# A change to a kernel

A Trainium2 kernel in raw Bass. Each change is traced through the code before it is run; then its result is given, and at the end why.

## The inputs

From the reference program:

~~~python
kernel_name = 'mk_early_fusion_d2_tok_img512_r4_2fc042'
~~~

The reference program's inputs, by name, type and shape:

~~~text
x: float32 [64, 3, 224, 224]
txt: float32 [64, 128, 128]
L0_tok_W: float32 [128, 2352]
L0_tok_b: float32 [128]
L0_tok_class_token: float32 [1, 128]
L0_tok_pos_embed: float32 [65, 128]
L0_attn_gamma: float32 [128]
L0_attn_w_qkv: float32 [128, 1536]
L0_attn_w_out: float32 [512, 128]
L0_ffn_Wr: float32 [128, 8]
L0_ffn_W1: float32 [8, 128, 512]
L0_ffn_b1: float32 [8, 512]
L0_ffn_W2: float32 [8, 512, 128]
L0_ffn_b2: float32 [8, 128]
L1_attn_phazor: complex64 [16, 32]
L1_attn_amplitude: float32 [16]
L1_attn_last_conv_init: complex64 [16, 32, 32]
L1_attn_wq_w: float32 [512, 128]
L1_attn_wq_b: float32 [512]
L1_attn_wk_w: float32 [512, 128]
L1_attn_wk_b: float32 [512]
L1_attn_wv_w: float32 [512, 128]
L1_attn_wv_b: float32 [512]
L1_attn_wout_w: float32 [128, 512]
L1_attn_wout_b: float32 [128]
L1_ffn_gate_w: float32 [8, 128]
L1_ffn_gate_b: float32 [8]
L1_ffn_sw1: float32 [2, 512, 128]
L1_ffn_sb1: float32 [2, 512]
L1_ffn_sw2: float32 [2, 128, 512]
L1_ffn_sb2: float32 [2, 128]
L1_ffn_rw1: float32 [8, 512, 128]
L1_ffn_rb1: float32 [8, 512]
L1_ffn_rw2: float32 [8, 128, 512]
L1_ffn_rb2: float32 [8, 128]
~~~

## The kernel

This version passes the check below. Parts that the changes do not touch are left out, as marked.

~~~python
from contextlib import ExitStack
# ... lines 2 to 7 stand in the diff
AX = mybir.AxisListType
ds = bass.ds
P = 128
B, SEQ = 64, 193
PATCHES, TXT = 64, 128
T = B * SEQ
PAIR = 2 * SEQ
NP = B // 2
KROWS, KCH = 112, 21
TOKW = 512
F = 512
FC = F // P
CAP = 1024
# ... lines 21 to 31 stand in the diff
            self.ratio = sb("ratio", PAIR)
        self.mean_ready, self.centred, self.squared, self.var_ready, self.logged, self.scaled, \
            self.normed = (sem(n) for n in ("mean_ready", "centred", "squared", "var_ready",
                                            "logged", "scaled", "normed"))
        if rms:
            self.inverse, self.ratio_ready, self.ratio_logged, self.logs_added = (
                sem(n) for n in ("inverse", "ratio_ready", "ratio_logged", "logs_added"))
def norm_tensor(nc, pe, n, i, h, averager, bank):
    nc.tensor.matmul(bank[:, 0:PAIR], averager[:, :], h[:, ds(i * PAIR, PAIR)],
                     start=True, stop=True).then_inc(n.mean_ready, 1)
    pe.wait_ge(n.squared, i + 1)
    nc.tensor.matmul(bank[:, 0:PAIR], averager[:, :], n.square[:, :],
                     start=True, stop=True).then_inc(n.var_ready, 1)
def norm_scalar(nc, act, n, i, eps):
    act.wait_ge(n.centred, i + 1)
    nc.scalar.activation(n.square[:, :], n.centred_x[:, :], ACT.Square).then_inc(n.squared, 1)
    act.wait_ge(n.var_ready, i + 1)
# ... lines 49 to 57 left out
def norm_vector(nc, dve, n, i, h, gain=None):
    dve.wait_ge(n.mean_ready, i + 1)
    nc.vector.tensor_tensor(n.centred_x[:, :], h[:, ds(i * PAIR, PAIR)], n.bank[:, 0:PAIR],
                            ALU.subtract).then_inc(n.centred, 1)
    if n.rms:
        dve.wait_ge(n.inverse, i + 1)
        nc.vector.scalar_tensor_tensor(n.ratio[:, :], n.bank[:, 0:PAIR], float(P), n.ratio[:, :],
                                       ALU.mult, ALU.mult).then_inc(n.ratio_ready, 1)
        dve.wait_ge(n.ratio_ready, 2 * i + 1)
        nc.vector.tensor_scalar_max(n.ratio[:, :], n.ratio[:, :], 1e-16).then_inc(n.ratio_ready, 1)
        dve.wait_ge(n.ratio_logged, i + 1)
        nc.vector.tensor_tensor(n.log_var[:, :], n.log_var[:, :], n.scale[:, :],
                                ALU.add).then_inc(n.logs_added, 1)
    dve.wait_ge(n.scaled, i + 1)
    dve.wait_ge(n.centred, i + 1)
    if gain is None:
        nc.vector.tensor_tensor(n.xn[:, :], n.centred_x[:, :], n.scale[:, :], ALU.mult).then_inc(n.normed, 1)
    else:
        nc.vector.scalar_tensor_tensor(n.xn[:, :], n.centred_x[:, :], gain[:, :], n.scale[:, :],
                                       ALU.mult, ALU.mult).then_inc(n.normed, 1)
# ... lines 78 to 84 stand in the diff
        pos = sb("emb_pos", [P, PATCHES + 1])
        cls = sb("emb_cls", [P, 1])
        bank = [ctx.enter_context(nc.psum_tensor(f"emb_ps{k}", [P, TOKW], F32)) for k in range(2)]
        w_in, small_in, text_in = sem("emb_w_in"), sem("emb_small_in"), sem("emb_text_in")
        patch_in = [sem(f"emb_patch_in{k}") for k in range(2)]
        summed, placed, cls_row = sem("emb_summed"), sem("emb_placed"), sem("emb_cls_row")
# ... lines 91 to 93 left out
        block = ctx.enter_context(nc.Block())
        @block.sync
        def _(sp):
            sp.dma_start(w[:, :, :], a["tok_w"]).then_inc(w_in, 16)
            for k in range(2):
                sp.dma_start(patch[k][:, :, :], a["patches"][k]).then_inc(patch_in[k], 16)
            for k in range(2, steps):
                sp.wait_ge(summed, k - 1)
                sp.dma_start(patch[k % 2][:, :, :], a["patches"][k]).then_inc(patch_in[k % 2], 16)
        @block.scalar
        def _(act):
            act.dma_start(bias[:, :], a["tok_b"]).then_inc(small_in, 16)
            act.dma_start(pos[:, :], a["pos"]).then_inc(small_in, 16)
            act.dma_start(cls[:, :], a["cls"]).then_inc(small_in, 16)
            act.dma_start(hv[:, :, PATCHES + 1:SEQ], a["txt"]).then_inc(text_in, 16)
            act.wait_ge(text_in, 16)
        @block.tensor
        def _(pe):
            pe.wait_ge(w_in, 16)
            for k in range(steps):
                pe.wait_ge(patch_in[k % 2], 16 * (k // 2 + 1))
                if k >= 2:
                    pe.wait_ge(placed, k - 1)
                for c in range(KCH):
                    last = nc.tensor.matmul(bank[k % 2][:, :], w[:, c, :], patch[k % 2][:, c, :],
                                            start=(c == 0), stop=(c == KCH - 1))
                last.then_inc(summed, 1)
        @block.vector
        def _(dve):
            dve.wait_ge(small_in, 48)
            nc.vector.tensor_scalar(cls[:, :], cls[:, :], pos[:, 0:1], None, ALU.mult).then_inc(cls_row, 1)
            dve.wait_ge(cls_row, 1)
            nc.vector.tensor_copy(hv[:, :, 0:1], cls[:, :].unsqueeze(1).to_broadcast([P, B, 1]))
            for k in range(steps):
                dve.wait_ge(summed, k + 1)
                nc.vector.scalar_tensor_tensor(
                    hv[:, k * per:(k + 1) * per, 1:PATCHES + 1],
                    bank[k % 2][:, :].rearrange("p (b s) -> p b s", s=PATCHES), bias[:, :],
                    pos[:, 1:PATCHES + 1].unsqueeze(1).to_broadcast([P, per, PATCHES]),
                    ALU.add, ALU.mult).then_inc(placed, 1)
HEADS0 = 8
GROUPS0 = HEADS0
def rotary_attention(nc, h, a, averager, eps, ident):
# ... lines 137 to 143 stand in the diff
        wo = sb("wo", [P, J, P])
        gain = sb("gain", [P, 1])
        trig = sb("trig", [P, 2, 2, SEQ])
        part = [sb(f"part{k}", [P, 2, PAIR]) for k in range(2)]
        q = [sb(f"q{j}", [P, PAIR]) for j in range(J)]
        kz = [sb(f"kz{j}", [P, 2, PAIR]) for j in range(J)]
        v = [[sb(f"v{b}{m}", [P, F]) for m in range(2)] for b in range(2)]
# ... lines 151 to 154 left out
        total = sb("total", [P, 2, 2, 2])
        inv = sb("inv", [P, 2, 2, 2])
        bank = [ctx.enter_context(nc.psum_tensor(f"ra_ps{k}", [P, 512], F32)) for k in range(8)]
# ... lines 158 to 160 left out
        n.bank = misc
        consts_in, zeroed, gained = sem("consts_in"), sem("zeroed"), sem("gained")
        pair_done = sem("pair_done")
# ... lines 164 to 167 left out
        transposed, t_copied0, t_copied1, weighted, o_copied, out_summed = (
            sem(x) for x in ("transposed", "t_copied0", "t_copied1", "weighted", "o_copied", "out_summed"))
        rows = (P, REST)
        block = ctx.enter_context(nc.Block())
        @block.sync
        def _(sp):
            for dst, src in ((wqk[:, :, :, :], a["wqk"]), (wv[:, :], a["wv0"]), (wo[:, :, :], a["wo0"]),
                             (gain[:, :], a["gamma"]), (trig[:, :, :, :], a["rope"])):
                sp.dma_start(dst, src).then_inc(consts_in, 16)
# ... lines 177 to 316 left out
        def _(dve):
# ... lines 318 to 322 left out
            with dve.Fori(0, NP) as i:
# ... lines 324 to 335 left out
                for step in range(GROUPS0 + 2):
# ... lines 337 to 347 left out
                    if 0 <= g < GROUPS0:
# ... lines 349 to 351 left out
                        for m in range(2):
                            nc.vector.reciprocal(inv[:rows[m], g % 2, m, :],
                                                 total[:rows[m], g % 2, m, :]).then_inc(inverted, 1)
                    g = step - 2
                    if 0 <= g < GROUPS0:
                        dve.wait_ge(transposed, 8 * i + g + 1)
                        if g >= 2:
                            dve.wait_ge(weighted, 8 * i + g - 1)
                        nc.vector.tensor_copy(prob_t[g % 2][:, 0, :, :], tp[0][:, 0:PAIR].rearrange(
                            "p (s n) -> p s n", s=2)).then_inc(t_copied0, 1)
# ... lines 362 to 428 stand in the diff
        bits = sb("bits", [P, 32], I32)
        col = lambda k, dt=F32: sb(k, [P, 1], dt)
        mx, negm, tot, rinv, cnt, need, offset = (col(k) for k in ("mx", "negm", "tot", "rinv", "cnt", "need", "offset"))
        cur, cand, mask, flip, thr = (col(k, I32) for k in ("cur", "cand", "mask", "flip", "thr"))
        mrow = sb("mrow", [1, P])
        m8 = sb("m8", [1, E])
        one = sb("one", [1, 1])
        ps = [ctx.enter_context(nc.psum_tensor(f"et_ps{k}", [P, 512], F32)) for k in range(2)]
        loaded, vec, ten, sca, stored = (sem(k) for k in ("loaded", "vec", "ten", "sca", "stored"))
        counted, spread, kept = sem("counted"), sem("spread"), sem("kept")
        link = sem("link")
        block = ctx.enter_context(nc.Block())
        @block.sync
        def _(sp):
            sp.dma_start(x[:, :], logits_d.rearrange("e (g t) -> (e g) t", g=G)).then_inc(loaded, 16)
            for dst, src in ((same[:, :], a["same"]), (before[:, :], a["before"]), (bits[:, :], a["bits"])):
                sp.dma_start(dst, src).then_inc(loaded, 16)
            sp.wait_ge(vec, 5)
            sp.dma_start(weights_d.rearrange("e (g t) -> (e g) t", g=G), cum[:, :]).then_inc(stored, 16)
            sp.wait_ge(stored, 16)
# ... lines 449 to 465 left out
        def _(act):
            act.wait_ge(vec, 3)
            nc.scalar.activation(ex[:, :], x[:, :], ACT.Exp, bias=negm[:, :], accum_out=tot[:, :]).then_inc(sca, 1)
        @block.vector
        def _(dve):
# ... lines 471 to 513 left out
            V.tensor_scalar(need[:, :], ps[1][:, 0:1], -1.0, float(CAP), ALU.mult, ALU.add).then_inc(link, 1)
            dve.wait_ge(link, base + 5)
            V.tensor_tensor_scan(cum[:, :], eq[:, :], eq[:, :], 0.0, ALU.add, ALU.max).then_inc(vec, 1)
# ... lines 517 to 520 left out
            V.scalar_tensor_tensor(cum[:, :], cum[:, :], offset[:, :], eq[:, :], ALU.add, ALU.subtract).then_inc(link, 1)
            dve.wait_ge(link, base + 7)
            V.scalar_tensor_tensor(cum[:, :], cum[:, :], need[:, :], eq[:, :], ALU.is_lt, ALU.mult).then_inc(link, 1)
            dve.wait_ge(link, base + 8)
# ... lines 525 to 637 stand in the diff
            sem(k) for k in ("loaded", "shifted", "exped", "link", "ready", "stored"))
        block = ctx.enter_context(nc.Block())
        of = lambda d: bass.AP(d.tensor, 0, [[SEQ, B], [T, E], [1, SEQ]])
        @block.sync
        def _(sp):
            sp.dma_start(x[:, :, :], of(logits_d)).then_inc(loaded, 16)
            sp.wait_ge(ready, 1)
            sp.dma_start(of(weights_d), ex[:, :, :]).then_inc(stored, 16)
            sp.wait_ge(stored, 16)
        @block.scalar
        def _(act):
            act.wait_ge(shifted, 1)
            nc.scalar.activation(ex[:, :, :], ex[:, :, :], ACT.Exp).then_inc(exped, 1)
        @block.vector
        def _(dve):
# ... lines 653 to 673 left out
            linked(V.reciprocal(inv[:, :], total[:, :]))
            linked(V.scalar_tensor_tensor(ex[:, :, :].rearrange("p e s -> p (e s)"),
                                          rank[:, :, :].rearrange("p e s -> p (e s)"), 2.0,
                                          ex[:, :, :].rearrange("p e s -> p (e s)"), ALU.is_lt, ALU.mult))
            V.tensor_tensor(ex[:, :, :], ex[:, :, :], per_expert(inv), ALU.mult).then_inc(ready, 1)
def phase_attention(nc, h, a, averager, eps, powers_d):
    H1, D1 = 16, 32
    J = H1 // 2
    KEYS = SEQ + VIRT
    rows = (P, REST + VIRT)
# ... lines 684 to 690 stand in the diff
        kz = sb("kz", [P, J, 2, 2, KEYS])
        v = [[sb(f"v{b}{m}", [P, F]) for m in range(2)] for b in range(2)]
        consts_in, stored, mask_in = sem("consts_in"), sem("stored"), sem("mask_in")
        with ExitStack() as ctx2:
            sb2 = lambda n, s: ctx2.enter_context(nc.sbuf_tensor("pb_" + n, s, F32))
# ... lines 696 to 704 left out
            link, rooted, sized, amp_exped, powers_ready = (
                sem(k) for k in ("link", "rooted", "sized", "amp_exped", "powers_ready"))
# ... lines 707 to 709 left out
            def _(sp):
# ... lines 711 to 719 left out
                W = 2 * SEQ
                for m, first, step, r0, r1 in ((0, ZERO, H1 * W - 1, 0, P), (1, ZERO - P, H1 * W - 1, 0, REST),
                                               (1, ZERO + 1, 0, REST, REST + VIRT)):
                    src = bass.AP(powers_d.tensor, first, [[step, r1 - r0], [W, H1], [1, SEQ]])
# ... lines 724 to 726 left out
            def _(act):
                act.wait_ge(consts_in, 80)
                nc.scalar.activation(amp[:, :], amp[:, :], ACT.Exp, scale=-1.0).then_inc(amp_exped, 1)
                act.wait_ge(sized, 1)
                nc.scalar.activation(size[:, :], size[:, :], ACT.Sqrt).then_inc(rooted, 1)
# ... lines 732 to 804 left out
        w_in, pair_done, projected, turned, v_summed, v_biased, scored, masked, weighted, y_copied, out_summed = (
            sem(k) for k in ("w_in", "pair_done", "projected", "turned", "v_summed", "v_biased", "scored",
                             "masked", "weighted", "y_copied", "out_summed"))
        block = ctx.enter_context(nc.Block())
        @block.sync
        def _(sp):
            for dst, src in ((wqk[:, :, :], a["wqk1"]), (wv[:, :], a["wv1"]), (wo[:, :, :], a["wo1"]),
                             (bqk[:, :], a["bqk1"]), (bv[:, :], a["bv1"]), (bo[:, :], a["bo1"])):
                sp.dma_start(dst, src).then_inc(w_in, 16)
# ... lines 814 to 867 left out
        def _(act):
            with act.Fori(0, NP) as i:
                act.wait_ge(pair_done, 1 + i)
                norm_scalar(nc, act, n, i, eps)
                for c in range(FC):
                    act.wait_ge(weighted, 16 * i + 4 * c + 4)
                    nc.scalar.activation(y[:, c, :], acc[c % 2][:, 0:PAIR], ACT.Copy).then_inc(y_copied, 1)
        @block.vector
        def _(dve):
# ... lines 877 to 879 left out
            with dve.Fori(0, NP) as i:
# ... lines 881 to 904 left out
                for g in range(GR):
                    j = g // 2
                    dve.wait_ge(scored, 16 * i + g + 1)
                    if g >= 3:
                        dve.wait_ge(weighted, 16 * i + g - 2)
                    for m in range(2):
                        nc.vector.tensor_tensor(
# ... lines 912 to 914 left out
                            ALU.mult).then_inc(masked, 1)
                dve.wait_ge(out_summed, i + 1)
                nc.vector.scalar_tensor_tensor(h[:, ds(i * PAIR, PAIR)], misc[:, 0:PAIR], bo[:, :],
                                               h[:, ds(i * PAIR, PAIR)], ALU.add, ALU.add).then_inc(pair_done, 1)
def program(nc, a, out):
    with ExitStack() as ctx:
        sb = lambda n, s: ctx.enter_context(nc.sbuf_tensor(n, s, F32))
        h = sb("stream", [P, T])
        averager, ident, eps = sb("averager", [P, P]), sb("identity", [P, P]), sb("epsilon", [P, 1])
# ... lines 924 to 932 stand in the diff
                sp.wait_ge(ident_in, 16)
            @block.vector
            def _(dve):
                nc.vector.memset(averager[:, :], 1.0 / P)
                nc.vector.memset(eps[:, :], LN_EPS)
# ... lines 938 to 950 stand in the diff
                @block.sync
                def _(sp):
                    sp.dma_start(h[:, :], a["h_init"]).then_inc(ident_in, 16)
                    sp.wait_ge(ident_in, 32)
# ... lines 955 to 958 left out
            def _(sp):
                sp.dma_start(out, h[:, :]).then_inc(out_stored, 16)
                sp.wait_ge(out_stored, 16)
STAGES = (0, 1, 2, 3, 4)
def _laid_out(np, x, txt, L0_tok_W, L0_tok_b, L0_tok_class_token, L0_tok_pos_embed, L0_attn_gamma,
# ... lines 964 to 982 left out
        for part in range(2):
# ... lines 984 to 987 left out
    d["wo0"] = c(L0_attn_w_out.reshape(4, P, P).transpose(1, 0, 2))
    d["gamma"] = c(L0_attn_gamma.reshape(P, 1))
# ... lines 990 to 993 left out
    cs = np.stack([np.cos(angle), sign * np.sin(angle)], axis=1).astype(np.float32)
    d["rope"] = c(np.stack([cs * np.float32(0.125), cs], axis=1))
    d["ident"] = np.eye(P, dtype=np.float32)
# ... lines 997 to 1009 stand in the diff
    part = np.arange(P)
    d["same"] = (part[:, None] // 16 == part[None, :] // 16).astype(np.float32)
    d["before"] = ((part[:, None] // 16 == part[None, :] // 16) & (part[:, None] < part[None, :])).astype(np.float32)
    bits = (np.uint32(1) << (31 - np.arange(32)).astype(np.uint32)).view(np.int32)
    d["bits"] = c(np.broadcast_to(bits, (P, 32)))
    rows = lambda t: c(np.broadcast_to(t.reshape(8, 2, 1, 32, -1), (8, 2, 2, 32, t.size // 512))
                       .transpose(1, 2, 3, 0, 4).reshape(P, 8, -1))
    d["phazor"] = rows(L1_attn_phazor.view(np.float32).reshape(512, 2))
    last = L1_attn_last_conv_init.view(np.float32).reshape(512, 32, 2)
# ... lines 1019 to 1043 left out
~~~

## The check

Each version is built for the chip and then run in the instruction-level simulator with its race detector on. The run must end, and the outputs must be finite and agree with the reference within bounds. A version can fail by a data race, a semaphore race, a deadlock, NaN or inf, wrong values, a read of memory that it has not written, or a refusal by the build. The simulator fills memory that was never written with NaN and refuses most reads of bytes that still belong to an earlier tile.

## Change 1, to the kernel above

~~~diff
--- before.py
+++ after.py
@@ -2,6 +2,7 @@
 import concourse.bass as bass
 from concourse import mybir
 F32 = mybir.dt.float32
+F32R = mybir.dt.float32r
 I32 = mybir.dt.int32
 ACT = mybir.ActivationFunctionType
 ALU = mybir.AluOpType
@@ -21,11 +22,21 @@
 REST = SEQ - P
 VIRT = 32
 LN_EPS = 1e-5
+def semaphores(ctx, nc, prefix=""):
+    held = []
+    def give_back():
+        nc.clear_and_free_semaphores(held)
+        nc.all_engine_barrier()
+    ctx.callback(give_back)
+    def sem(name):
+        held.append(nc.alloc_semaphore(prefix + name))
+        return held[-1]
+    return sem
 class Norm:
     def __init__(self, ctx, nc, tag, rms=False):
         self.rms = rms
         sb = lambda n, w: ctx.enter_context(nc.sbuf_tensor(f"{tag}_{n}", [P, w], F32))
-        sem = lambda n: ctx.enter_context(nc.semaphore(f"{tag}_{n}"))
+        sem = semaphores(ctx, nc, tag + "_")
         self.centred_x, self.square, self.log_var, self.scale, self.xn = (
             sb(n, PAIR) for n in ("centred", "square", "logvar", "scale", "xn"))
         if rms:
@@ -78,7 +89,7 @@
 def embed(nc, h, a):
     with ExitStack() as ctx:
         sb = lambda n, s: ctx.enter_context(nc.sbuf_tensor(n, s, F32))
-        sem = lambda n: ctx.enter_context(nc.semaphore(n))
+        sem = semaphores(ctx, nc)
         patch = [sb(f"emb_patch{k}", [KROWS, KCH, TOKW]) for k in range(2)]
         w = sb("emb_w", [KROWS, KCH, P])
         bias = sb("emb_bias", [P, 1])
@@ -137,7 +148,7 @@
     J = HEADS0 // 2
     with ExitStack() as ctx:
         sb = lambda n, s: ctx.enter_context(nc.sbuf_tensor("ra_" + n, s, F32))
-        sem = lambda n: ctx.enter_context(nc.semaphore("ra_" + n))
+        sem = semaphores(ctx, nc, "ra_")
         n = Norm(ctx, nc, "ra_n", rms=True)
         wqk = sb("wqk", [P, 2 * J, 2, P])
         wv = sb("wv", [P, F])
@@ -362,67 +373,140 @@
                 dve.wait_ge(out_summed, i + 1)
                 nc.vector.tensor_tensor(h[:, ds(i * PAIR, PAIR)], h[:, ds(i * PAIR, PAIR)], misc[:, 0:PAIR],
                                         ALU.add).then_inc(pair_done, 1)
-def router_logits(nc, h, averager, eps, tag, weight, gate_bias, logits_d):
-    E = 8
+def normalise(nc, h, averager, eps, tag, xn_d, gain_d=None, router=None):
+    K, E = 4, 8
+    rms = gain_d is not None
     with ExitStack() as ctx:
-        sem = lambda n: ctx.enter_context(nc.semaphore(tag + "_" + n))
-        n = Norm(ctx, nc, tag + "_n")
-        wr = ctx.enter_context(nc.sbuf_tensor(tag + "_wr", [P, E], F32))
-        bias = ctx.enter_context(nc.sbuf_tensor(tag + "_bias", [E, 1], F32))
-        out = ctx.enter_context(nc.sbuf_tensor(tag + "_out", [E, 2, PAIR], F32))
-        bank = [ctx.enter_context(nc.psum_tensor(f"{tag}_ps{k}", [P, 512], F32)) for k in range(2)]
-        n.bank = bank[0]
-        w_need = 16 if gate_bias is None else 32
-        w_in, summed, copied, stored, pair_done = (
-            sem(x) for x in ("w_in", "summed", "copied", "stored", "pair_done"))
+        sb = lambda n, s: ctx.enter_context(nc.sbuf_tensor(f"{tag}_{n}", s, F32))
+        sem = semaphores(ctx, nc, tag + "_")
+        centred, square, log_var, scale, xn = (sb(n, [P, K, PAIR]) for n in
+                                               ("centred", "square", "logvar", "scale", "xn"))
+        ratio = sb("ratio", [P, K, PAIR]) if rms else None
+        gain = sb("gain", [P, 1])
+        wr, bias, logits = sb("wr", [P, E]), sb("bias", [E, 1]), sb("logits", [E, K, PAIR])
+        bank = [ctx.enter_context(nc.psum_tensor(f"{tag}_ps{k}", [P, 512], F32)) for k in range(2 * K)]
+        consts_in, gained = sem("consts_in"), sem("gained")
+        mean_ready, centred_ready, squared, var_ready, logged, scaled, normed = (
+            sem(n) for n in ("mean_ready", "centred", "squared", "var_ready", "logged", "scaled", "normed"))
+        inverse, ratio_ready, ratio_logged, logs_added = (
+            sem(n) for n in ("inverse", "ratio_ready", "ratio_logged", "logs_added"))
+        stored = [sem(f"stored{k}") for k in range(K)]
+        summed, copied = sem("summed"), sem("copied")
+        logits_stored = [sem(f"logits_stored{k}") for k in range(K)]
+        consts = [(gain[:, :], gain_d)] if rms else []
+        if router:
+            weight_d, bias_d, logits_d = router
+            consts += [(wr[:, :], weight_d)] + ([(bias[:, :], bias_d)] if bias_d is not None else [])
         block = ctx.enter_context(nc.Block())
         @block.sync
         def _(sp):
-            sp.dma_start(wr[:, :], weight).then_inc(w_in, 16)
-            if gate_bias is not None:
-                sp.dma_start(bias[:, :], gate_bias).then_inc(w_in, 16)
-            with sp.Fori(0, NP // 2) as i2:
-                for k in range(2):
-                    sp.wait_ge(copied, 1 + 2 * i2 + k + 1)
-                    sp.dma_start(logits_d[:, ds((2 * i2 + k) * PAIR, PAIR)], out[:, k, :]).then_inc(stored, 16)
-            sp.wait_ge(stored, 1 + 16 * NP)
+            for dst, src in consts:
+                sp.dma_start(dst, src).then_inc(consts_in, 16)
+            with sp.Fori(0, NP // K) as n:
+                for k in range(K):
+                    sp.wait_ge(normed, K * n + k + 1)
+                    sp.dma_start(xn_d[:, ds((K * n + k) * PAIR, PAIR)], xn[:, k, :]).then_inc(stored[k], 16)
+                if router:
+                    for k in range(K):
+                        sp.wait_ge(copied, K * n + k + 2)
+                        sp.dma_start(logits_d[:, ds((K * n + k) * PAIR, PAIR)],
+                                     logits[:, k, :]).then_inc(logits_stored[k], 16)
+            for k in range(K):
+                sp.wait_ge(stored[k], 1 + 16 * (NP // K))
+                if router:
+                    sp.wait_ge(logits_stored[k], 1 + 16 * (NP // K))
         @block.tensor
         def _(pe):
-            pe.wait_ge(w_in, w_need)
-            with pe.Fori(0, NP) as i:
-                pe.wait_ge(n.normed, 1 + i)
-                norm_tensor(nc, pe, n, i, h, averager, bank[0])
-                pe.wait_ge(n.normed, 1 + i + 1)
-                pe.wait_ge(copied, 1 + i)
-                nc.tensor.matmul(bank[1][:E, 0:PAIR], wr[:, :], n.xn[:, :], start=True, stop=True).then_inc(summed, 1)
+            if consts:
+                pe.wait_ge(consts_in, 16 * len(consts))
+            with pe.Fori(0, NP // K) as n:
+                for k in range(K):
+                    pe.wait_ge(scaled, 1 + K * n)
+                    nc.tensor.matmul(bank[k][:, 0:PAIR], averager[:, :], h[:, ds((K * n + k) * PAIR, PAIR)],
+                                     start=True, stop=True).then_inc(mean_ready, 1)
+                for k in range(K):
+                    pe.wait_ge(squared, K * n + k + 1)
+                    nc.tensor.matmul(bank[k][:, 0:PAIR], averager[:, :], square[:, k, :],
+                                     start=True, stop=True).then_inc(var_ready, 1)
+                if router:
+                    for k in range(K):
+                        pe.wait_ge(normed, K * n + k + 1)
+                        pe.wait_ge(copied, 1 + K * n)
+                        nc.tensor.matmul(bank[K + k][:E, 0:PAIR], wr[:, :], xn[:, k, :],
+                                         start=True, stop=True).then_inc(summed, 1)
         @block.scalar
         def _(act):
-            with act.Fori(0, NP) as i:
-                act.wait_ge(n.normed, 1 + i)
-                norm_scalar(nc, act, n, i, eps)
+            act.sem_inc(scaled, 1)
+            with act.Fori(0, NP // K) as n:
+                for k in range(K):
+                    act.wait_ge(centred_ready, K * n + k + 1)
+                    nc.scalar.activation(square[:, k, :], centred[:, k, :], ACT.Square).then_inc(squared, 1)
+                for k in range(K):
+                    act.wait_ge(var_ready, K * n + k + 1)
+                    nc.scalar.activation(log_var[:, k, :], bank[k][:, 0:PAIR], ACT.Ln,
+                                         bias=eps[:, :]).then_inc(logged, 1)
+                    if rms:
+                        act.wait_ge(logged, K * n + k + 1)
+                        nc.scalar.activation(ratio[:, k, :], log_var[:, k, :], ACT.Exp, scale=-1.0).then_inc(inverse, 1)
+                if rms:
+                    for k in range(K):
+                        act.wait_ge(ratio_ready, 2 * (K * n + k) + 2)
+                        nc.scalar.activation(scale[:, k, :], ratio[:, k, :], ACT.Ln).then_inc(ratio_logged, 1)
+                for k in range(K):
+                    act.wait_ge(logged, K * n + k + 1)
+                    if rms:
+                        act.wait_ge(logs_added, K * n + k + 1)
+                    nc.scalar.activation(scale[:, k, :], log_var[:, k, :], ACT.Exp, scale=-0.5).then_inc(scaled, 1)
         @block.vector
         def _(dve):
-            dve.wait_ge(w_in, w_need)
-            for primed in (n.normed, copied, stored):
+            for primed in stored + logits_stored + [copied]:
                 dve.sem_inc(primed, 1)
-            with dve.Fori(0, NP // 2) as i2:
-                for k in range(2):
-                    i = 2 * i2 + k
-                    dve.wait_ge(n.normed, 1 + i)
-                    norm_vector(nc, dve, n, i, h)
-                    dve.wait_ge(summed, i + 1)
-                    dve.wait_ge(stored, 1 + 16 * i2 + 16 * i2)
-                    if gate_bias is None:
-                        nc.vector.tensor_copy(out[:, k, :], bank[1][:E, 0:PAIR]).then_inc(copied, 1)
+            if rms:
+                dve.wait_ge(consts_in, 16 * len(consts))
+                nc.vector.tensor_scalar(gain[:, :], gain[:, :], float(P) ** 0.5, None, ALU.mult).then_inc(gained, 1)
+                dve.wait_ge(gained, 1)
+            elif consts:
+                dve.wait_ge(consts_in, 16 * len(consts))
+            with dve.Fori(0, NP // K) as n:
+                for k in range(K):
+                    dve.wait_ge(mean_ready, K * n + k + 1)
+                    nc.vector.tensor_tensor(centred[:, k, :], h[:, ds((K * n + k) * PAIR, PAIR)], bank[k][:, 0:PAIR],
+                                            ALU.subtract).then_inc(centred_ready, 1)
+                if rms:
+                    for k in range(K):
+                        dve.wait_ge(inverse, K * n + k + 1)
+                        nc.vector.scalar_tensor_tensor(ratio[:, k, :], bank[k][:, 0:PAIR], float(P), ratio[:, k, :],
+                                                       ALU.mult, ALU.mult).then_inc(ratio_ready, 1)
+                        dve.wait_ge(ratio_ready, 2 * (K * n + k) + 1)
+                        nc.vector.tensor_scalar_max(ratio[:, k, :], ratio[:, k, :], 1e-16).then_inc(ratio_ready, 1)
+                    for k in range(K):
+                        dve.wait_ge(ratio_logged, K * n + k + 1)
+                        nc.vector.tensor_tensor(log_var[:, k, :], log_var[:, k, :], scale[:, k, :],
+                                                ALU.add).then_inc(logs_added, 1)
+                for k in range(K):
+                    dve.wait_ge(scaled, K * n + k + 2)
+                    dve.wait_ge(stored[k], 1 + 16 * n)
+                    if rms:
+                        nc.vector.scalar_tensor_tensor(xn[:, k, :], centred[:, k, :], gain[:, :], scale[:, k, :],
+                                                       ALU.mult, ALU.mult).then_inc(normed, 1)
                     else:
-                        nc.vector.tensor_scalar(out[:, k, :], bank[1][:E, 0:PAIR], bias[:, :], None,
-                                                ALU.add).then_inc(copied, 1)
+                        nc.vector.tensor_tensor(xn[:, k, :], centred[:, k, :], scale[:, k, :],
+                                                ALU.mult).then_inc(normed, 1)
+                if router:
+                    for k in range(K):
+                        dve.wait_ge(summed, K * n + k + 1)
+                        dve.wait_ge(logits_stored[k], 1 + 16 * n)
+                        if bias_d is None:
+                            nc.vector.tensor_copy(logits[:, k, :], bank[K + k][:E, 0:PAIR]).then_inc(copied, 1)
+                        else:
+                            nc.vector.tensor_scalar(logits[:, k, :], bank[K + k][:E, 0:PAIR], bias[:, :], None,
+                                                    ALU.add).then_inc(copied, 1)
 def expert_choice_weights(nc, a, ident, logits_d, weights_d):
     E, G = 8, 16
     W = T // G
     with ExitStack() as ctx:
         sb = lambda n, s, dt=F32: ctx.enter_context(nc.sbuf_tensor("et_" + n, s, dt))
-        sem = lambda n: ctx.enter_context(nc.semaphore("et_" + n))
+        sem = semaphores(ctx, nc, "et_")
         x, ex, gt, eq, cum = (sb(k, [P, W]) for k in ("x", "ex", "gt", "eq", "cum"))
         same = sb("same", [P, P])
         before = sb("before", [P, P])
@@ -525,113 +609,156 @@
             V.tensor_tensor(gt[:, :], gt[:, :], cum[:, :], ALU.add).then_inc(link, 1)
             dve.wait_ge(link, base + 9)
             V.scalar_tensor_tensor(cum[:, :], ex[:, :], rinv[:, :], gt[:, :], ALU.mult, ALU.mult).then_inc(vec, 1)
-def experts(nc, h, a, tag, averager, eps, shared, w1_d, b1_d, w2_d, b2_d, weights_d):
+def experts(nc, h, tag, xn_d, shared, w1_d, b1_d, w2_d, b2_d, weights_d):
     ROUTED = 8
     E = shared + ROUTED
     Q = E * FC
+    RING = 4
+    LAG = 3
     with ExitStack() as ctx:
-        sb = lambda n, s: ctx.enter_context(nc.sbuf_tensor(f"{tag}_{n}", s, F32))
-        sem = lambda n: ctx.enter_context(nc.semaphore(f"{tag}_{n}"))
-        n = Norm(ctx, nc, tag + "_n")
-        w1, w2 = sb("w1", [P, E, F]), sb("w2", [P, E, FC, P])
+        sb = lambda n, s, dt=F32: ctx.enter_context(nc.sbuf_tensor(f"{tag}_{n}", s, dt))
+        sem = semaphores(ctx, nc, tag + "_")
+        whole = [sb(f"whole{k}", [P, 2 * F]) for k in range(2)]
+        w = [sb(f"w_{part}", [P, E, 2 * F], F32R) for part in ("high", "low")]
         b1, b2 = sb("b1", [P, E, FC]), sb("b2", [P, E])
+        x_whole = [sb(f"x_whole{k}", [P, PAIR]) for k in range(2)]
+        x = [[sb(f"x_{part}{k}", [P, PAIR], F32R) for part in ("high", "low")] for k in range(2)]
         hidden = sb("hidden", [P, 3, PAIR])
+        hid = [sb(f"hidden_{part}", [P, RING, PAIR], F32R) for part in ("high", "low")]
         weighted = sb("weighted", [P, 2, PAIR])
-        total = sb("total", [P, PAIR])
+        total = sb("total", [P, 2, PAIR])
         wt = [sb(f"wt{k}", [P, ROUTED, PAIR]) for k in range(2)]
-        bank = [ctx.enter_context(nc.psum_tensor(f"{tag}_ps{k}", [P, 512], F32)) for k in range(6)]
-        n.bank = bank[5]
-        up_bank, down_bank = bank[0:3], bank[3:5]
-        w_in, up_done, gelu_done, down_done, scaled, added, pair_done = (
-            sem(k) for k in ("w_in", "up_done", "gelu_done", "down_done", "weighted", "added", "pair_done"))
-        wt_in = [sem(f"wt_in{k}") for k in range(2)]
+        bank = [ctx.enter_context(nc.psum_tensor(f"{tag}_ps{k}", [P, 512], F32)) for k in range(RING + 2)]
+        up_bank, down_bank = bank[0:RING], bank[RING:]
+        whole_in = [sem(f"whole_in{k}") for k in range(2)]
+        b_in, w_high, w_split, x_high, x_split, up_done, gelu_done, h_high, h_split, down_done, scaled, added, \
+            pair_done = (sem(k) for k in ("b_in", "w_high", "w_split", "x_high", "x_split", "up_done", "gelu_done",
+                                          "h_high", "h_split", "down_done", "scaled", "added", "pair_done"))
+        x_in, wt_in = ([sem(f"{s}_in{k}") for k in range(2)] for s in ("x", "wt"))
         block = ctx.enter_context(nc.Block())
         @block.sync
         def _(sp):
-            for dst, src in ((w1[:, :, :], w1_d), (w2[:, :, :, :], w2_d), (b1[:, :, :], b1_d), (b2[:, :], b2_d)):
-                sp.dma_start(dst, src).then_inc(w_in, 16)
-            with sp.Fori(0, NP // 2) as i2:
+            for dst, src in ((b1[:, :, :], b1_d), (b2[:, :], b2_d)):
+                sp.dma_start(dst, src).then_inc(b_in, 16)
+            for e in range(E):
+                if e >= 2:
+                    sp.wait_ge(w_split, e - 1)
+                sp.dma_start(whole[e % 2][:, 0:F], w1_d[:, e, :]).then_inc(whole_in[e % 2], 16)
+                sp.dma_start(whole[e % 2][:, F:2 * F], w2_d[:, e, :]).then_inc(whole_in[e % 2], 16)
+            with sp.Fori(0, NP // 2) as n:
                 for k in range(2):
-                    i = 2 * i2 + k
-                    sp.wait_ge(scaled, 1 + i2 * (2 * E))
-                    src = bass.AP(weights_d.tensor, i * PAIR, [[0, P], [T, ROUTED], [1, PAIR]])
-                    sp.dma_start(wt[k][:, :, :], src).then_inc(wt_in[k], 16)
+                    sp.wait_ge(x_split, 2 * n + k + 1)
+                    sp.dma_start(x_whole[k][:, :], xn_d[:, ds((2 * n + k) * PAIR, PAIR)]).then_inc(x_in[k], 16)
+                    sp.wait_ge(scaled, (2 * n + k + 1) * E)
+                    sp.dma_start(wt[k][:, :, :], bass.AP(weights_d.tensor, (2 * n + k) * PAIR,
+                                                         [[0, P], [T, ROUTED], [1, PAIR]])).then_inc(wt_in[k], 16)
         @block.tensor
         def _(pe):
-            pe.wait_ge(w_in, 64)
-            for primed in (up_done, down_done):
-                pe.sem_inc(primed, 1)
-            with pe.Fori(0, NP) as i:
-                pe.wait_ge(n.normed, 1 + i)
-                norm_tensor(nc, pe, n, i, h, averager, n.bank)
-                pe.wait_ge(n.normed, 1 + i + 1)
-                for q in range(Q + 2):
-                    if q < Q:
-                        e, c = q // FC, q % FC
-                        pe.wait_ge(gelu_done, 1 + i * Q + max(q - 2, 0))
-                        nc.tensor.matmul(up_bank[q % 3][:, 0:PAIR], w1[:, e, c * P:(c + 1) * P], n.xn[:, :],
-                                         start=True, stop=True).then_inc(up_done, 1)
-                    if q >= 2:
-                        q2 = q - 2
-                        e, c = q2 // FC, q2 % FC
-                        pe.wait_ge(gelu_done, 1 + i * Q + q2 + 1)
+            def product(out, w_at, x_high, x_low, start, stop):
+                nc.tensor.matmul(out, w[0][w_at], x_high, start=start, stop=False)
+                nc.tensor.matmul(out, w[0][w_at], x_low, start=False, stop=False)
+                return nc.tensor.matmul(out, w[1][w_at], x_high, start=False, stop=stop)
+            pe.wait_ge(w_split, E)
+            with pe.Fori(0, NP // 2) as n:
+                for q in range(2 * Q + LAG):
+                    if q < 2 * Q:
+                        k, e, c = q // Q, q % Q // FC, q % FC
+                        if q % Q == 0:
+                            pe.wait_ge(x_split, 2 * n + k + 3)
+                        pe.wait_ge(gelu_done, 1 + n * 2 * Q + max(q - RING + 1, 0))
+                        product(up_bank[q % RING][:, 0:PAIR], (slice(None), e, slice(c * P, (c + 1) * P)),
+                                x[k][0][:, :], x[k][1][:, :], True, True).then_inc(up_done, 1)
+                    if q >= LAG:
+                        q2 = q - LAG
+                        e, c = q2 % Q // FC, q2 % FC
+                        pe.wait_ge(h_split, 1 + n * 2 * Q + q2 + 1)
                         if c == 0:
-                            pe.wait_ge(scaled, 1 + i * E + max(e - 1, 0))
-                        nc.tensor.matmul(down_bank[e % 2][:, 0:PAIR], w2[:, e, c, :], hidden[:, q2 % 3, :],
-                                         start=(c == 0), stop=(c == FC - 1)).then_inc(down_done, 1)
+                            pe.wait_ge(scaled, 2 * E + n * 2 * E + max(q2 // FC - 1, 0))
+                        product(down_bank[q2 // FC % 2][:, 0:PAIR], (slice(None), e, slice(F + c * P, F + (c + 1) * P)),
+                                hid[0][:, q2 % RING, :], hid[1][:, q2 % RING, :],
+                                c == 0, c == FC - 1).then_inc(down_done, 1)
         @block.scalar
         def _(act):
-            act.wait_ge(w_in, 64)
             act.sem_inc(gelu_done, 1)
-            with act.Fori(0, NP) as i:
-                act.wait_ge(n.normed, 1 + i)
-                norm_scalar(nc, act, n, i, eps)
-                for q in range(Q):
-                    act.wait_ge(up_done, 1 + i * Q + q + 1)
-                    act.wait_ge(down_done, 1 + i * Q + max(q - 2, 0))
-                    nc.scalar.activation(hidden[:, q % 3, :], up_bank[q % 3][:, 0:PAIR], ACT.Gelu,
-                                         bias=b1[:, q // FC, q % FC:q % FC + 1]).then_inc(gelu_done, 1)
+            act.wait_ge(b_in, 32)
+            with act.Fori(0, NP // 2) as n:
+                for q in range(2 * Q):
+                    act.wait_ge(up_done, n * 2 * Q + q + 1)
+                    act.wait_ge(h_split, 1 + n * 2 * Q + max(q - 2, 0))
+                    nc.scalar.activation(hidden[:, q % 3, :], up_bank[q % RING][:, 0:PAIR], ACT.Gelu,
+                                         bias=b1[:, q % Q // FC, q % FC:q % FC + 1]).then_inc(gelu_done, 1)
         @block.gpsimd
         def _(pool):
-            with pool.Fori(0, NP) as i:
-                for e in range(1, E):
-                    pool.wait_ge(scaled, 1 + i * E + e + 1)
-                    if e > 1:
-                        pool.wait_ge(added, i * (E - 1) + e - 1)
-                    nc.gpsimd.tensor_tensor(total[:, :], total[:, :], weighted[:, e % 2, :],
-                                            ALU.add).then_inc(added, 1)
+            with pool.Fori(0, NP // 2) as n:
+                for k in range(2):
+                    for e in range(1, E):
+                        pool.wait_ge(scaled, 2 * E + (2 * n + k) * E + e + 1)
+                        if e > 1:
+                            pool.wait_ge(added, 1 + (2 * n + k) * (E - 1) + e - 1)
+                        nc.gpsimd.tensor_tensor(total[:, k, :], total[:, k, :], weighted[:, e % 2, :],
+                                                ALU.add).then_inc(added, 1)
         @block.vector
         def _(dve):
-            dve.wait_ge(w_in, 64)
-            for primed in (n.normed, scaled):
-                dve.sem_inc(primed, 1)
-            with dve.Fori(0, NP // 2) as i2:
-                for k in range(2):
-                    i = 2 * i2 + k
-                    dve.wait_ge(up_done, 1 + i * Q)
-                    norm_vector(nc, dve, n, i, h)
-                    dve.wait_ge(wt_in[k], 16 * i2 + 16)
-                    for e in range(E):
-                        dve.wait_ge(down_done, 1 + i * Q + FC * e + FC)
-                        if e > 2:
-                            dve.wait_ge(added, i * (E - 1) + e - 2)
-                        dst = weighted[:, e % 2, :] if e else total[:, :]
-                        if e < shared:
-                            nc.vector.tensor_scalar(dst, down_bank[e % 2][:, 0:PAIR],
-                                                    b2[:, e:e + 1], None, ALU.add).then_inc(scaled, 1)
-                        else:
-                            nc.vector.scalar_tensor_tensor(
-                                dst, down_bank[e % 2][:, 0:PAIR], b2[:, e:e + 1],
-                                wt[k][:, e - shared, :], ALU.add, ALU.mult).then_inc(scaled, 1)
-                    dve.wait_ge(added, (i + 1) * (E - 1))
-                    nc.vector.tensor_tensor(h[:, ds(i * PAIR, PAIR)], h[:, ds(i * PAIR, PAIR)], total[:, :],
-                                            ALU.add).then_inc(pair_done, 1)
-                    dve.wait_ge(pair_done, i + 1)
+            V = nc.vector
+            dve.sem_inc(scaled, 2 * E)
+            dve.sem_inc(x_split, 2)
+            dve.sem_inc(h_split, 1)
+            dve.sem_inc(down_done, 1)
+            dve.sem_inc(added, 1)
+            for e in range(E):
+                dve.wait_ge(whole_in[e % 2], 32 * (e // 2 + 1))
+                V.tensor_copy(w[0][:, e, :], whole[e % 2][:, :]).then_inc(w_high, 1)
+                dve.wait_ge(w_high, e + 1)
+                V.tensor_tensor(w[1][:, e, :], whole[e % 2][:, :], w[0][:, e, :].bitcast(F32),
+                                ALU.subtract).then_inc(w_split, 1)
+            dve.wait_ge(b_in, 32)
+            def split_x(n, k):
+                dve.wait_ge(x_in[k], 16 * n + 16)
+                V.tensor_copy(x[k][0][:, :], x_whole[k][:, :]).then_inc(x_high, 1)
+                dve.wait_ge(x_high, 2 * n + k + 1)
+                V.tensor_tensor(x[k][1][:, :], x_whole[k][:, :], x[k][0][:, :].bitcast(F32),
+                                ALU.subtract).then_inc(x_split, 1)
+            def scale(n, k, e):
+                g = k * E + e
+                dve.wait_ge(down_done, 1 + n * 2 * Q + FC * (g + 1))
+                if e:
+                    dve.wait_ge(added, 1 + (2 * n + k) * (E - 1) + max(e - 2, 0))
+                dst = weighted[:, e % 2, :] if e else total[:, k, :]
+                sums = down_bank[g % 2][:, 0:PAIR]
+                if e < shared:
+                    V.tensor_scalar(dst, sums, b2[:, e:e + 1], None, ALU.add).then_inc(scaled, 1)
+                else:
+                    if e == shared:
+                        dve.wait_ge(wt_in[k], 16 * n + 16)
+                    V.scalar_tensor_tensor(dst, sums, b2[:, e:e + 1], wt[k][:, e - shared, :],
+                                           ALU.add, ALU.mult).then_inc(scaled, 1)
+            def add_to_stream(n, k):
+                dve.wait_ge(added, 1 + (2 * n + k + 1) * (E - 1))
+                V.tensor_tensor(h[:, ds((2 * n + k) * PAIR, PAIR)], h[:, ds((2 * n + k) * PAIR, PAIR)],
+                                total[:, k, :], ALU.add).then_inc(pair_done, 1)
+            with dve.Fori(0, NP // 2) as n:
+                split_x(n, 0)
+                for q in range(2 * Q):
+                    dve.wait_ge(gelu_done, 1 + n * 2 * Q + q + 1)
+                    dve.wait_ge(down_done, 1 + n * 2 * Q + max(q - RING + 1, 0))
+                    V.tensor_copy(hid[0][:, q % RING, :], hidden[:, q % 3, :]).then_inc(h_high, 1)
+                    dve.wait_ge(h_high, n * 2 * Q + q + 1)
+                    V.tensor_tensor(hid[1][:, q % RING, :], hidden[:, q % 3, :], hid[0][:, q % RING, :].bitcast(F32),
+                                    ALU.subtract).then_inc(h_split, 1)
+                    if q == FC:
+                        split_x(n, 1)
+                    if q >= FC + LAG - 1 and (q - LAG + 1) % FC == 0:
+                        g = (q - LAG + 1) // FC - 1
+                        scale(n, g // E, g % E)
+                    if q == Q + 3 * FC:
+                        add_to_stream(n, 0)
+                scale(n, 1, E - 1)
+                add_to_stream(n, 1)
 def top2_weights(nc, logits_d, weights_d):
     E = 8
     with ExitStack() as ctx:
         sb = lambda n, s: ctx.enter_context(nc.sbuf_tensor("t2_" + n, s, F32))
-        sem = lambda n: ctx.enter_context(nc.semaphore("t2_" + n))
+        sem = semaphores(ctx, nc, "t2_")
         x, ex, beats, rank = (sb(k, [B, E, SEQ]) for k in ("x", "ex", "beats", "rank"))
         top, total, inv = (sb(k, [B, SEQ]) for k in ("top", "total", "inv"))
         loaded, shifted, exped, link, ready, stored = (
@@ -684,7 +811,7 @@
     GR = 2 * J
     with ExitStack() as ctx:
         sb = lambda n, s: ctx.enter_context(nc.sbuf_tensor("pa_" + n, s, F32))
-        sem = lambda n: ctx.enter_context(nc.semaphore("pa_" + n))
+        sem = semaphores(ctx, nc, "pa_")
         bank = [ctx.enter_context(nc.psum_tensor(f"pa_ps{k}", [P, 512], F32)) for k in range(8)]
         trig = sb("trig", [P, J, SEQ])
         mask = sb("mask", [P, 2, H1, SEQ])
@@ -924,9 +1051,13 @@
         scratch = lambda n, s: nc.dram_tensor(n, s, F32, kind="Internal").ap()
         logits0, weights0, logits1, weights1 = (scratch(n, [8, T]) for n in
                                                 ("logits0", "weights0", "logits1", "weights1"))
+        xn_d = scratch("normed", [P, T])
         powers_d = scratch("powers", [P, 16, 2 * SEQ])
         ident_in, out_stored = (ctx.enter_context(nc.semaphore(n)) for n in ("ident_in", "out_stored"))
         with nc.Block() as block:
+            @block.scalar
+            def _(act):
+                nc.scalar.preload_act_table_set("natural_log_exp_and_others")
             @block.sync
             def _(sp):
                 sp.dma_start(ident[:, :], a["ident"]).then_inc(ident_in, 16)
@@ -938,13 +1069,13 @@
         stages = [
             lambda: embed(nc, h, a),
             lambda: rotary_attention(nc, h, a, averager, eps, ident),
-            lambda: (router_logits(nc, h, averager, eps, "ec", a["wr"], None, logits0),
+            lambda: (normalise(nc, h, averager, eps, "n1", xn_d, router=(a["wr"], None, logits0)),
                      expert_choice_weights(nc, a, ident, logits0, weights0),
-                     experts(nc, h, a, "x0", averager, eps, 0, a["e0_w1"], a["e0_b1"], a["e0_w2"], a["e0_b2"], weights0)),
+                     experts(nc, h, "x0", xn_d, 0, a["e0_w1"], a["e0_b1"], a["e0_w2"], a["e0_b2"], weights0)),
             lambda: phase_attention(nc, h, a, averager, eps, powers_d),
-            lambda: (router_logits(nc, h, averager, eps, "rt", a["gate_w"], a["gate_b"], logits1),
+            lambda: (normalise(nc, h, averager, eps, "n3", xn_d, router=(a["gate_w"], a["gate_b"], logits1)),
                      top2_weights(nc, logits1, weights1),
-                     experts(nc, h, a, "x1", averager, eps, 2, a["e1_w1"], a["e1_b1"], a["e1_w2"], a["e1_b2"], weights1)),
+                     experts(nc, h, "x1", xn_d, 2, a["e1_w1"], a["e1_b1"], a["e1_w2"], a["e1_b2"], weights1)),
         ]
         if "h_init" in a:
             with nc.Block() as block:
@@ -997,13 +1128,13 @@
     d["wr"] = c(L0_ffn_Wr)
     d["e0_w1"] = c(L0_ffn_W1.transpose(1, 0, 2))
     d["e0_b1"] = c(L0_ffn_b1.reshape(8, FC, P).transpose(2, 0, 1))
-    d["e0_w2"] = c(L0_ffn_W2.reshape(8, FC, P, P).transpose(2, 0, 1, 3))
+    d["e0_w2"] = c(L0_ffn_W2.reshape(8, FC, P, P).transpose(2, 0, 1, 3).reshape(P, 8, F))
     d["e0_b2"] = c(L0_ffn_b2.T)
     w1 = np.concatenate([L1_ffn_sw1, L1_ffn_rw1])
     w2 = np.concatenate([L1_ffn_sw2, L1_ffn_rw2])
     d["e1_w1"] = c(w1.transpose(2, 0, 1))
     d["e1_b1"] = c(np.concatenate([L1_ffn_sb1, L1_ffn_rb1]).reshape(10, FC, P).transpose(2, 0, 1))
-    d["e1_w2"] = c(w2.reshape(10, P, FC, P).transpose(3, 0, 2, 1))
+    d["e1_w2"] = c(w2.reshape(10, P, FC, P).transpose(3, 0, 2, 1).reshape(P, 10, F))
     d["e1_b2"] = c(np.concatenate([L1_ffn_sb2, L1_ffn_rb2]).T)
     d["gate_w"] = c(L1_ffn_gate_w.T)
     d["gate_b"] = c(L1_ffn_gate_b.reshape(8, 1))
~~~

### Trace

1. The hunks in order.
- `F32R` is added.
- `semaphores()` allocates, and registers `give_back` (clear, free, barrier). `Norm`, `embed`, `rotary_attention`, `expert_choice_weights`, `top2_weights` and `phase_attention` use it.
- `router_logits` becomes `normalise`: K=4 slots, 8 PSUM banks, output to DRAM `xn_d`, optional router logits.
- `experts` reads `xn_d`, splits operands into high and low F32R, uses an up ring of 4 and 2 down banks, and lags down by 3.
- `program` gains `xn_d` and an activation-table preload. `_laid_out` flattens w2.

2. `give_back`: does the clear run while an engine still waits? `ctx.callback` is registered before `ctx.enter_context(nc.Block())`, so on unwinding the Block exits first, then the clear, then the barrier. DMA semaphores have waits inside the blocks: `text_in` 16, `small_in` 48, `patch_in`, and in `experts` `b_in`, `whole_in`, `x_in` and `wt_in`. Last compute increments such as `placed` and `pair_done` have no waiter and rest on what Block exit does, whose code is not printed. The passing `embed` leaves its final write unwaited at Block exit, so the later stages already depend on that exit finishing the engines' work.

3. `normalise`, PE banks. Trip n=0: `scaled` is primed to 1, so the mean goes into banks 0..3. The variance overwrites bank k after `squared >= k+1`, which follows DVE's read through `centred_ready`. Trip n=1 waits `scaled >= 5`, so all four Exps are done, and each follows its Ln read of the bank. Last trip n=7 waits 29 = 1+28. Banks 4..7 are rewritten after `copied >= 1+4n`, with `copied` primed to 1: all copies of the earlier trip. No collision appears.

4. `normalise`, SBUF reuse.
- `xn[k]` in trip n+1 waits `stored[k] >= 1+16(n+1)`, and DVE has already passed `summed`, so both readers are done.
- Can ACT overwrite `scale[k]` before DVE's multiply has read it? ACT's trip n+1 Exp needs `var_ready`, hence `centred_ready` of n+1. DVE issues that after `summed` reached 4n+4, which PE sent after `normed` 4n+4. Both calls pass a router, so the chain exists.
- `centred` written then read on DVE could be stale, since the Trainium skill (VectorE) warns that the pipeline drain does not make a same-engine read-after-write safe. Here `scaled >= 4n+k+2` lies behind `centred_ready` through ACT and PE, which closes it.
- `log_var` and `square` are rewritten only after their own Exp and `var_ready` have passed.

5. `normalise`, priming and end. `stored[k]` has DVE's +1 and DMA's +16. The DMA follows `normed`, issued by DVE after the +1, so the wait for 1 cannot be met by a partial DMA count. The Trainium skill (DMA) wants one semaphore per in-flight slot, and there is one per k. SP ends at 1+16*8 = 129 on all eight, so `xn_d` and the logits have landed. `consts` holds one entry for n1 and two for n3, and DVE and PE wait 16 or 32. `rms` is false in both calls, so `gain` is never read unwritten.

6. `experts` weights. e=0,1 load freely. e=2 waits `w_split >= 1`, meaning expert 0's subtraction is done; e=9 waits 8, expert 7. DVE waits `32*(e//2+1)`, matching two DMAs per slot. The subtract waits `w_high >= e+1`. The w2 layout `[p, e, c*P+out]` agrees with `F + c * P`. The low part is `whole - high`, so high·high + high·low + low·high drops only low·low. The F32R operands are written by DVE copies and subtractions, and 386 columns fit one bank.

7. Space for x1, E=10: w 81920, whole 8192, biases 200, x_whole 3088, x 6176, hidden 4632, hid 12352, weighted 3088, total 3088, wt 24704, making 147440. Adding h 49408 and about 1.1 KB of constants gives roughly 197.9 KB against the about 208 KiB usable. PSUM takes 6 of 8 banks.

8. `experts` rings, Q=32, 2Q=64.
- up q=0..3 waits `gelu_done >= 1`; q=4 waits 2 (gelu 0 done); q=63 waits 61 (gelu 59). Bank q%4 is free each time.
- gelu q=3 waits `h_split >= 2`, so slot 0 of `hidden` has been split. In trip n+1, q=0 waits 1+64, so all splits are done although 64%3 is 1.
- split q=4 waits `down_done >= 2`, so `hid` slot 0 has been consumed.
- down for q2=8 (g=2) waits `scaled >= 2E+1`, so down bank 0 is drained.
- `start` is set only on the first of a group's twelve down matmuls, and each group has its own bank among those open.

9. Does DVE's in-order stream deadlock? The first scale comes at q=6, g=0, and needs `down_done >= 5`, downs 0..3. Down 3 runs in PE trip 6 after up 6, which needs gelu 0..2; it also needs splits through 3, already issued. At q=10, g=1 needs downs 4..7: PE trip 10, up 10 needing gelu 0..6 and splits through 7. Down 8 needs g=0 scaled, issued at q=6. Last: q=62 gives g=14, and the loop's tail scales g=15. PE's down 60 needs 14 scaled, g=0..13, issued by q=58. For E=10, q=78 gives g=18 and the tail 19. No cycle is found.

10. x and wt. `x_split` is primed to 2; PE waits 3 for pair 0 and 4 at q=Q. `split_x(n,1)` at q=4 needs x_in[1]; before that SP waits `scaled >= (2n+1)E` for wt[0], at n=1 3E, which is pair 0 of trip 0. That is already met. x[1] is overwritten after `gelu_done` of trip n, so the earlier trip's ups are finished. wt[1] in trip 1 waits 4E, all of trip 0.

11. Pool and totals. `weighted[e%2]` waits for the add of e-2; e=1 and e=2 wait for every add of the previous pair. Pool's add for e waits `scaled` e+1 and its own previous add. `add_to_stream(n,0)` at q=44 (E=8) follows pair 0's last scale at q=34, and waits `added >= 1+7` in trip 0. The alternating `total[:, k]` keeps the next pair's first write away from Pool. Primed values in `added` and `down_done` precede foreign increments, since Pool and PE first need a real scale or split from DVE.

12. The preload names `natural_log_exp_and_others`, a shipped set in the Trainium skill (ScalarE). The call's builder rules are not printed, nor are those for F32R outputs on DVE.

13. Forecast: nothing traced fails. The riskiest new access is the overwrite of `hid[q % RING]` under PE's lagged reads, closed by `dve.wait_ge(down_done, 1 + n * 2 * Q + max(q - RING + 1, 0))`. What risk remains is a builder refusal over F32R or the semaphore calls, so a pass is expected.

Verdict before the run: it passes the check (chance of passing: 80 in 100).

### Result

The version passed the check.

## Why change 1 passed

A near version failed with a data race:

~~~text
RaceCondition: Single-core race (core 0)
WRITE(x0_weighted) without proper synchronization with prior op READ(x0_weighted) which is Pool instruction #943, but this WRITE is only synchronized with Pool instructions through #941.
Prior Instruction I-2768 :  PL TensorTensor wait:S[x0_added]>=R[Pool_tmp_2765] out=[dt.float32@x0_total_set:[[772, 128], [1, 386]]] in=[dt.float32@x0_total_set:[[772, 128], [1, 386]], dt.float32@x0_weighted_set+386:[[772, 128], [1, 386]]] op=AluOpType.add  update:S[x0_added]++1
[cut]
~~~

From that version to this one (the hunks that bear on the fault; 8 others are left out):

~~~diff
--- before.py
+++ after.py
@@ -685,5 +695,5 @@
                         pool.wait_ge(scaled, 2 * E + (2 * n + k) * E + e + 1)
                         if e > 1:
-                            pool.wait_ge(added, (2 * n + k) * (E - 1) + e - 1)
+                            pool.wait_ge(added, 1 + (2 * n + k) * (E - 1) + e - 1)
                         nc.gpsimd.tensor_tensor(total[:, k, :], total[:, k, :], weighted[:, e % 2, :],
                                                 ALU.add).then_inc(added, 1)
@@ -695,4 +705,5 @@
             dve.sem_inc(h_split, 1)
             dve.sem_inc(down_done, 1)
+            dve.sem_inc(added, 1)
             for e in range(E):
                 dve.wait_ge(whole_in[e % 2], 32 * (e // 2 + 1))
@@ -711,6 +722,6 @@
                 g = k * E + e
                 dve.wait_ge(down_done, 1 + n * 2 * Q + FC * (g + 1))
-                if e > 2:
-                    dve.wait_ge(added, (2 * n + k) * (E - 1) + e - 2)
+                if e:
+                    dve.wait_ge(added, 1 + (2 * n + k) * (E - 1) + max(e - 2, 0))
                 dst = weighted[:, e % 2, :] if e else total[:, k, :]
                 sums = down_bank[g % 2][:, 0:PAIR]
@@ -723,5 +734,5 @@
                                            ALU.add, ALU.mult).then_inc(scaled, 1)
             def add_to_stream(n, k):
-                dve.wait_ge(added, (2 * n + k + 1) * (E - 1))
+                dve.wait_ge(added, 1 + (2 * n + k + 1) * (E - 1))
                 V.tensor_tensor(h[:, ds((2 * n + k) * PAIR, PAIR)], h[:, ds((2 * n + k) * PAIR, PAIR)],
                                 total[:, k, :], ALU.add).then_inc(pair_done, 1)
~~~

The version holds at the place where the near version raced: reuse of `weighted[:, e % 2, :]` across pairs. DVE writes slot 1 for e=1, and Pool's adds read it. With E=8 (x0) Pool's adds run e=1..7, so the last reader of slot 1 in a pair is e=7, and of slot 0 it is e=6.

In `scale`, the near version waited on `added` only under `if e > 2:`. So e=1 and e=2 of the next pair had no wait of their own on the earlier pair's adds. `add_to_stream(n, 0)` does wait for them all, but it is issued at `q == Q + 3 * FC`, which is 44 for E=8: after pair 1's e=1 scale at q=42, and before its e=2 scale at q=46. So e=2 was covered by DVE's order and e=1 was not. The message fits: a WRITE of `x0_weighted` against a Pool read at offset 386, which is slot 1, ordered only through Pool #941 while the reader is #943. The pair is e=1 of pair 1 against pair 0's e=7 add, since every other write of slot 1 comes after a wait that covers its last reader.

Now `if e:` waits `1 + (2 * n + k) * (E - 1) + max(e - 2, 0)`. For n=0, k=1, e=1 that is 1+7=8: the primed 1 plus all seven adds. For e=3 it is 9, which covers e=1 of the same pair. `dve.sem_inc(added, 1)` and the three shifted waits keep the counts consistent. The rule comes from the code and the message.

The trace in hindsight. The forecast was right. Step 11 decided it: "e=1 and e=2 wait for every add of the previous pair" is exactly the wait that the near version lacked, though step 13 ranked `hid` as the riskiest access instead.

Recounted: step 7's items sum to 147440; step 9's g=0 at q=6 and g=14 at q=62, with g=15 in the tail; step 11's pair 0 last scale at q=34 and q=44 for the addition. All agree with the code. 

Step 2 rested on Block exit, which is not printed, and step 12 on unprinted builder rules. The pass settles both for the checker: the semaphore clears, the preload and the F32R operands were accepted. Chip behaviour: not run.

To carry over. When a two-slot buffer is reused across loop groups, check the first writes of each new group against the last cross-engine reads of the previous one; a wait guarded by `if e > 2:` leaves those writes unordered unless an earlier wait on the same engine covers them.
